# Decoder layer with self attention, cross attention and a top-two expert mixture

A Trainium2 kernel in raw Bass, and a series of changes to it. Each change is traced through the code, then its result is given.

The kernel runs 16 attention steps, eight for self attention and eight for cross attention, with one program per engine and hand-placed semaphores between them. The projections, gate scores and expert products use three passes over a high and a low plane, which ACT and DVE (or Pool) split from fp32. The 14 tiles of 128 tokens in `acc` are transposed on PE, scored by the gate, and scattered by Pool into `sorted_dram` by expert. PE then runs 35 expert tiles whose results ACT stores to `products_dram`, and Pool gathers them back into `gathered`. DVE combines the two gathered rows per token, prepares layer-norm statistics group by group over `M_GROUPS`, ACT applies them, and SP stores each group to `out`.

## The inputs

The reference program's inputs, by name, type and shape:

~~~text
x: float32 [8, 224, 512]
ctx_1024: float32 [8, 750, 512]
mask_BxSxS2_bf0: bool [8, 224, 750]
L0_attn_Wq: float32 [512, 512]
L0_attn_bq: float32 [512]
L0_attn_Wk: float32 [512, 512]
L0_attn_bk: float32 [512]
L0_attn_Wv: float32 [512, 512]
L0_attn_bv: float32 [512]
L0_attn_Wo: float32 [512, 512]
L0_attn_bo: float32 [512]
L0_attn_prior_lambda: float32 []
L0_xattn_Wq: float32 [512, 512]
L0_xattn_Wk: float32 [512, 512]
L0_xattn_Wv: float32 [512, 512]
L0_xattn_Wout: float32 [512, 512]
L0_xattn_b_out: float32 [512]
L0_ffn_We: float32 [8, 512, 512]
L0_ffn_be: float32 [8, 512]
L0_ffn_Wg: float32 [8, 512]
L0_ffn_bg: float32 [8]
~~~

## The kernel

This version passes the check below. Parts that the changes do not touch are left out, as marked.

~~~python
from contextlib import ExitStack
import concourse.bass as bass
from concourse import mybir
F32 = mybir.dt.float32
F32R = mybir.dt.float32r
I32 = mybir.dt.int32
U32 = mybir.dt.uint32
U8 = mybir.dt.uint8
BF16 = mybir.dt.bfloat16
ALU = mybir.AluOpType
ACT = mybir.ActivationFunctionType
B, S, D = 8, 224, 512
H, HD = 16, 32
NE, TOP = 8, 8
P = 128
KC = D // P
HC = P // HD
T = 112
NT = S // T
STEPS = 2 * B
TOKENS = B * S
MT = TOKENS // P
ST = 2 * TOKENS // P + NE - 1
EARLY = 8
GROUPS = ((0, EARLY), (EARLY, MT))
FOURS = ((0, 4), (4, 8), (8, 12), (12, 14))
LOADS = ((0, 4), (4, 8), (8, 10), (10, 12), (12, 14))
ROOT = float(HD) ** 0.5
SCALE = 1.0 / ROOT
EPS = 1e-5
MASKED = -1.0e30
LOWEST = -3.0e38
RSQRT_MAGIC = float(0x5F3759DF)
LT, LC, LV = 3, 4, 5
DRAIN = H + LV
P_RING = 4
TURN_SLOTS = {"self": {("x", 0): 0, ("x", 1): 1},
              "cross": {("c", 0): 0, ("c", 1): 1, ("x", 0): 1, ("x", 1): 2}}
OUT_SLOTS = (2, 5)
ATT_SLOT = (3, 5)
STACK_DMAS = 12
LN_OPS = 15
SELF_SLOT = {"k": 1, "q": 0, "v": 2, "o": 3}
CROSS_SLOT = {"k": 4, "q": 0, "v": 5, "o": 1}
EXPERT = 6
# ... lines 46 to 52 left out
JOBS = weight_jobs()
JOBS_AT = {}
# ... lines 55 to 105 left out
def schedule(nxt, with_output):
    slots, end = fill_slots(nxt, with_output) if nxt else last_fill_slots()
    assert not nxt or end[("p", 3)] == H - 1
    return slots, end
def leaves_at(end, n):
    return [fill for fill, slot in end.items() if slot == n]
def load_count(job):
    return sum(j[1:3] == JOBS[job][1:3] for j in JOBS[:job + 1])
def lo_count(job, eng):
    return sum(JOBS[m][3] == eng for m in range(job + 1))
def decoder_layer(nc, a, out):
    with ExitStack() as ctx:
        def sb(name, shape, dt=F32, stack=ctx):
            return stack.enter_context(nc.sbuf_tensor(name, shape, dt))
        def sem(name):
            return ctx.enter_context(nc.semaphore(name))
        x1_dram = nc.dram_tensor("x1_rows", (B, S, D), F32).ap()
        x2_dram = nc.dram_tensor("x2_rows", (B, S, D), F32).ap()
        sorted_dram = nc.dram_tensor("sorted_rows", (ST * P, D), F32).ap()
        products_dram = nc.dram_tensor("product_rows", (ST * P, D), F32).ap()
        raw_weights = {}
        def weight_slot(s, stack):
            with ExitStack() as raw:
                raw_weights[s] = sb(f"raw_weights{s}", [P, 2, KC, D], F32, raw)
            return sb(f"weights{s}", [P, 2, KC, D], F32R, stack)
# ... lines 131 to 221 left out
        def bank(name):
            return ctx.enter_context(nc.psum_tensor(name, [P, 512], F32))
# ... lines 224 to 267 left out
        def head(i, n):
            return i * H + n + 1
        def copies(i, n):
            if n < 0:
                i, n = i - 1, n + H
            if n % 4 == 3:
                return copied_act, i * (H // 4) + n // 4 + 1
            return copied_dve, i * (H - H // 4) + n - n // 4 + 1
# ... lines 276 to 281 left out
        def cross(kind):
            return kind == "cross"
        def key_tiles(kind, qt):
            return qt + 1 if cross(kind) else NT
        def turned_at(kind, qt, kt):
            if cross(kind) and kt == 1:
                return S
            return kt * S + qt * T
        def turned_cols(kind):
            return S + T if cross(kind) else NT * S
        def slots_of(kind):
            return CROSS_SLOT if cross(kind) else SELF_SLOT
        def sources(kind):
            return (src_x, src_c) if cross(kind) else (src_x, src_x)
        def projection_bias(kind, what, c):
            return qkv_bias[:, {"q": 0, "k": 1, "v": 2}[what], c:c + 1]
        FILLS = (("k", 0), ("q", 0), ("k", 1), ("q", 1))
        PLANE = {"q": 0, "k": 2}
        def three_passes(ps, stationary, moving):
            steps = [(sl, ml, c) for c in range(KC) for sl, ml in ((0, 0), (0, 1), (1, 0))]
            return [(ps, stationary(sl, c), moving(ml, c), n == 0, n == len(steps) - 1)
                    for n, (sl, ml, c) in enumerate(steps)]
        def run(matmuls):
            last = None
            for ps, lhs, rhs, first, end in matmuls:
                last = nc.tensor.matmul(ps, lhs, rhs, start=first, stop=end)
            return last
# ... lines 309 to 356 left out
        def value_fill(kind, t):
            w = weights[slots_of(kind)["v"]]
            src = sources(kind)[1]
            return three_passes(proj_bank[t][0:T, :], lambda hl, c: src[:, hl, c, t * T:t * T + T],
                                lambda hl, c: w[:, hl, c, :])
# ... lines 362 to 465 left out
        def act_split(act, dst_hi, ps, bias):
            if bias is None:
                return nc.scalar.activation(dst_hi, ps, ACT.Copy)
            return nc.scalar.activation(dst_hi, ps, ACT.Identity, bias=bias)
        def dve_split(dst_lo, ps, bias, src_hi):
            if bias is None:
                return nc.vector.tensor_tensor(dst_lo, ps, src_hi, ALU.subtract)
            return nc.vector.scalar_tensor_tensor(dst_lo, ps, bias, src_hi, ALU.add, ALU.subtract)
        def source_split(eng, s, kind, f, is_context, is_act):
# ... lines 475 to 478 left out
            if is_act:
                eng.wait_ge(full, j * 2 + f + 1)
                act_split(eng, dst[:, 0, 2 * f:2 * f + 2, :], ps, None).then_inc(hi_done, 1)
            else:
                eng.wait_ge(hi_done, j * 2 + f + 1)
                dve_split(dst[:, 1, 2 * f:2 * f + 2, :], ps, None, dst[:, 0, 2 * f:2 * f + 2, :]).then_inc(lo_done, 1)
        def projection_split(eng, s, kind, f, is_act):
            what, unit = FILLS[f]
# ... lines 487 to 522 left out
        def chunk_planes(slot, c):
            if slot >= EXPERT:
                e = slot - EXPERT
                return experts[:, e, 0, c, :], experts[:, e, 1, c, :], raw_experts[e][:, 1, c, :]
            return weights[slot][:, 0, c, :], weights[slot][:, 1, c, :], raw_weights[slot][:, 1, c, :]
        def chunk_hi(slot, c):
            hi, _, raw = chunk_planes(slot, c)
            nc.scalar.activation(hi, raw, ACT.Copy).then_inc(w_hi, 1)
        def chunk_lo(slot, c, which):
            hi, lo, raw = chunk_planes(slot, c)
            e = nc.vector if which == "dve" else nc.gpsimd
            e.tensor_tensor(lo, raw, hi, ALU.subtract).then_inc(w_lo[which], 1)
        def act_weight_hi(act, m):
            _, c, slot, _ = JOBS[m]
            if slot >= EXPERT:
                act.wait_ge(expert_in[slot - EXPERT], 16)
            else:
                act.wait_ge(raw_in[slot][c], 16 * load_count(m))
            chunk_hi(slot, c)
        def weight_lo(eng, m, which):
            _, c, slot, _ = JOBS[m]
            eng.wait_ge(w_hi, m + 1)
            chunk_lo(slot, c, which)
# ... lines 546 to 569 left out
        def fill_done(eng, i, nxt, what, f, is_act):
# ... lines 571 to 578 left out
            elif what == "l" and is_act:
                act_logits(eng, f)
        def act_norm_rows(act, i):
            act.wait_ge(ln_step, i * LN_OPS + LN_OPS)
            for t in range(NT):
                last = nc.scalar.activation(rows[:, t, :], rows[:, t, :], ACT.Identity,
                                            bias=neg_mean_rstd[:, t:t + 1], scale=rstd[:, t:t + 1])
            last.then_inc(rows_normed, 1)
# ... lines 587 to 630 left out
        def dve_keep_sum(dve, i, n):
            r = n % P_RING
            dve.wait_ge(exp_done, head(i, n))
            nc.vector.tensor_scalar(row_sum[:, r, :], row_sum[:, r, :], 0.5, None, ALU.max).then_inc(sum_kept, 1)
        def dve_recip(dve, i, kind, n):
            r = n % P_RING
# ... lines 637 to 641 left out
        def dve_add_rows(dve, i, t):
            if t == 0:
                dve.wait_ge(residual_ready, i + 1)
                if not (isinstance(i, int) and i == 0):
                    dve.wait_ge(rows_stored, i * 16)
            dve.wait_ge(o_full, i * 2 + t + 1)
            nc.vector.tensor_tensor(rows[:, t, :], proj_bank[t][0:T, :], residual[:, t, :],
                                    ALU.add).then_inc(rows_added, 1)
        def rsqrt_ops(var, mean, r, tmp, shift):
            v = nc.vector
            ops = [lambda: v.tensor_scalar(r.bitcast(I32), var.bitcast(I32), 1, None, ALU.logical_shift_right),
                   lambda: v.tensor_scalar(r.bitcast(I32), r.bitcast(I32), -1.0, RSQRT_MAGIC, ALU.mult, ALU.add)]
            for _ in range(3):
                ops += [lambda: v.tensor_tensor(tmp, r, r, ALU.mult),
                        lambda: v.scalar_tensor_tensor(tmp, tmp, -0.5, var, ALU.mult, ALU.mult),
                        lambda: v.scalar_tensor_tensor(r, tmp, 1.5, r, ALU.add, ALU.mult)]
            return ops + [lambda: v.scalar_tensor_tensor(shift, mean, -1.0, r, ALU.mult, ALU.mult)]
        def dve_ln_op(dve, i, k):
            if k == 0:
                dve.wait_ge(rows_added, i * 2 + 2)
                nc.vector.bn_stats(stats[:, 0, :], rows[:, 0, :])
                last = nc.vector.bn_stats(stats[:, 1, :], rows[:, 1, :])
            elif k == 1:
                wait_alone(dve, (ln_step, i * LN_OPS + k))
                nc.vector.bn_aggr(mean_var[:, 0, :], stats[:, 0, :])
                last = nc.vector.bn_aggr(mean_var[:, 1, :], stats[:, 1, :])
            elif k == 2:
                dve.wait_ge(ln_step, i * LN_OPS + k)
                last = nc.vector.tensor_scalar(var_eps[:, :], mean_var[:, :, 1], EPS, None, ALU.add)
            else:
                dve.wait_ge(ln_step, i * LN_OPS + k)
                last = rsqrt_ops(var_eps[:, :], mean_var[:, :, 0], rstd[:, :], newton[:, :],
                                 neg_mean_rstd[:, :])[k - 3]()
            last.then_inc(ln_step, 1)
        def dve_step(dve, i, kinds):
# ... lines 677 to 716 left out
            if not nxt:
                attended_split(dve, i, kind, 1, False)
        def pool_norm(pool, i, kind, n):
            r = n % P_RING
            pool.wait_ge(recip_ready, head(i, n))
            if cross(kind):
                for qt in range(NT):
# ... lines 724 to 730 left out
            last.then_inc(normed, 1)
        def pool_residual(pool, i, kind):
            pool.wait_ge(residual_in, i * 16 + 16)
            b = out_bias[:, 1 if cross(kind) else 0, :].rearrange("p (a b) -> p a b", a=1).broadcast_to((T, NT, D))
            nc.gpsimd.tensor_tensor(residual[:, :, :], residual[:, :, :], b, ALU.add).then_inc(residual_ready, 1)
        def pool_mask(pool, s):
            wait_alone(pool, (mask_in, (s - B) * 16 + 16), (biased, head(s - 1, 7)))
            nc.gpsimd.tensor_scalar(mask_bias[:, :, :], mask_u8[:, :, :], MASKED, None, ALU.mult).then_inc(bias_scaled, 1)
            wait_alone(pool, (bias_scaled, s - B + 1))
            nc.gpsimd.affine_select(out=mask_bias[:, :, :], in_=mask_bias[:, :, :], compare_op=ALU.is_ge,
                                    fill=MASKED, base=0, pattern=[[T, NT], [-1, S]],
                                    channel_multiplier=1).then_inc(bias_ready, 1)
        def pool_step(pool, i, kinds):
            before2, before, kind, nxt = kinds
            for n in range(H):
# ... lines 746 to 753 left out
        def load_matrix(sp, name):
            for matrix, c, slot, _ in JOBS:
                if matrix == name:
                    sp.dma_start(raw_weights[slot][:, 1, c, :], a[name][:, c, :]).then_inc(raw_in[slot][c], 16)
        def load_expert(sp, e):
            sp.dma_start(raw_experts[e][:, 1, :, :], a["experts"][e]).then_inc(expert_in[e], 16)
        def batch_rows(dram, b):
            return dram[b].rearrange("(t p) d -> p t d", p=T)
# ... lines 762 to 772 left out
        def load_residual(sp, i, kind):
            if not (isinstance(i, int) and i == 0):
                sp.wait_ge(rows_added, i * 2)
            src = batch_rows(x1_dram, i - B) if cross(kind) else batch_rows(a["x"], i)
            sp.dma_start(residual[:, :, :], src).then_inc(residual_in, 16)
        def load_mask(sp, s):
            if not (isinstance(s, int) and s == B):
                wait_alone(sp, (bias_scaled, s - B))
            sp.dma_start(mask_u8[:, :, :], a["mask"][s - B, 0:S, 0:S].rearrange("(t p) k -> p t k", p=T)).then_inc(mask_in, 16)
# ... lines 782 to 790 left out
        def store_rows(sp, i, kind):
            sp.wait_ge(rows_normed, i + 1)
            dst = batch_rows(x2_dram, i - B) if cross(kind) else batch_rows(x1_dram, i)
            sp.dma_start(dst, rows[:, :, :]).then_inc(rows_stored, 16)
        def place_values(sp, s, unit):
            used = [] if isinstance(s, int) and s == 0 else [(pv_done, head(s - 1, 8 * unit + 7))]
            wait_alone(sp, (v_copied, s * 2 + 2), *used)
            at = slice(unit * D // 2, (unit + 1) * D // 2)
            sp.dma_start(values[:, :, at], values_next[:, :, at]).then_inc(v_placed[unit], 16)
        def double_bias(sp, i):
            wait_alone(sp, (bias_ready, i - B + 1), (biased, i * H))
            sp.dma_start(late_bias[:, :, :], mask_bias[:, :, :]).then_inc(bias_doubled, 16)
# ... lines 803 to 815 left out
        def sp_step(sp, i, kinds, nxt2):
# ... lines 817 to 843 left out
            if isinstance(i, int) and i == STEPS - 2:
                sp.wait_ge(v_full, 2 * STEPS)
                sp.wait_ge(qk_full, 4 * STEPS - 1)
                load_tiles(sp, 0)
                load_tiles(sp, 1)
        def load_tiles(sp, n):
            lo, hi = LOADS[n]
            sp.wait_ge(rows_stored, 16 * (B + (hi * P + S - 1) // S))
            sp.dma_start(acc[:, lo:hi, :], x2_dram.rearrange("b s d -> (b s) d")[lo * P:hi * P, :].rearrange(
                "(t p) d -> p t d", p=P)).then_inc(acc_in[n], 16)
        def sp_experts(sp):
            load_residual(sp, STEPS - 1, "cross")
            store_rows(sp, STEPS - 2, "cross")
            load_tiles(sp, 3)
            first = TOKENS - S - 12 * P
            sp.dma_start(acc[0:first, 12, :], x2_dram[B - 2, S - first:S, :]).then_inc(acc_in[4], 16)
            sp.wait_ge(rows_normed, STEPS)
            for dst, src in ((acc[first:P, 12, :], rows[0:P - first, 0, :]), (acc[0:T - P + first, 13, :], rows[P - first:T, 0, :]),
                             (acc[T - P + first:P, 13, :], rows[:, 1, :])):
                sp.dma_start(dst, src).then_inc(acc_in[4], 16)
            sp.dma_start(tables_f[:, 0, :], a["before"]).then_inc(tables_in, 16)
            sp.dma_start(tables_f[:, 1, :], a["ones"]).then_inc(tables_in, 16)
            sp.dma_start(tile_iota[:, :], a["tile_iota"]).then_inc(tables_in, 16)
            for r in range(3):
                sp.dma_start(be_raw[r * NE:(r + 1) * NE, :], a["expert_bias"]).then_inc(be_in, 16)
            sp.wait_ge(o_full, 2 * STEPS)
            for e in range(2, 6):
                load_expert(sp, e)
# ... lines 872 to 878 left out
            sp.wait_ge(bias_full, MT)
            def load(j, s, wait=True):
                if wait:
                    sp.wait_ge(m_turned, MT + j - 1)
                sp.dma_start(rows_x[:, s, :], sorted_dram[bass.ds(j * P, P), :]).then_inc(rows_in[s], 16)
            load(0, 0, False)
            load(1, 1, False)
            with sp.Fori(1, ST // 2) as it:
                for s in range(2):
                    load(it * 2 + s, s)
            load(ST - 1, 0)
            for g, tiles in enumerate(M_GROUPS):
                sp.wait_ge(m_normed, g + 1)
                lo, hi = tiles
                sp.dma_start(out.rearrange("b s d -> (b s) d")[lo * P:hi * P, :].rearrange("(t p) d -> p t d", p=P),
                             acc[:, lo:hi, :]).then_inc(out_stored, 16)
            sp.wait_ge(out_stored, 16 * len(M_GROUPS))
        M_GROUPS = ((0, 4), (4, 8), (8, 12), (12, 14))
        M_LN = LN_OPS - 1
        LATE_JOBS = min(m for m, j in enumerate(JOBS) if j[0] == "e2")
        def tile_bank(t):
            return (proj_bank if t < EARLY else turn_bank)[t % 2]
        def pe_turn_tile(pe, t):
            for n, (lo, _) in enumerate(LOADS):
                if t == lo:
                    pe.wait_ge(acc_in[n], 64 if n == 4 else 16)
            if t < 2:
                pe.wait_ge(rows_added, 2 * (STEPS - 3) + t + 1)
            elif t in (EARLY, EARLY + 1):
                pe.wait_ge(*copies(STEPS - 1, H - 2 + t - EARLY))
            else:
                pe.wait_ge(m_lo, t - 1)
            for c in range(KC):
                last = nc.tensor.transpose(tile_bank(t)[:, c * P:c * P + P], acc[:, t, c * P:c * P + P], ident[:, :])
            last.then_inc(m_turned, 1)
        def pe_logits(pe, g):
            lo, hi = FOURS[g]
            pe.wait_ge(m_lo, hi)
            if g == 0:
                pe.wait_ge(gate_lo, 1)
            pe.wait_ge(rows_added, 2 * (STEPS - 2 if g < 2 else STEPS - 1) + g % 2 + 1)
            run(three_passes(proj_bank[g % 2][0:NE, 0:(hi - lo) * P], lambda hl, c: gate_w[:, hl, c, :],
                             lambda hl, c: x2t[:, lo % EARLY:lo % EARLY + hi - lo, hl, c, :])).then_inc(logits_full, 1)
        def pe_turn_logits(pe, group):
            pe.wait_ge(logits_copied, 2 * group + 2)
            lo, hi = GROUPS[group]
            for t in range(lo, hi):
                last = nc.tensor.transpose(proj_bank[0][:, (t - lo) * NE:(t - lo) * NE + NE],
                                           logits_t[:, t * P:t * P + P], ident[0:NE, 0:NE])
            last.then_inc(logits_turned, 1)
        def pe_last_output(pe, half):
            for h in (2 * half, 2 * half + 1):
                for m in range(6):
                    pe_output_piece(pe, STEPS - 1, "cross", h, m, (logits_added, 1 - h))
        def pe_experts(pe):
            pe_last_output(pe, 0)
            for t in (EARLY, EARLY + 1):
                pe_turn_tile(pe, t)
            pe_last_output(pe, 1)
            for g in (2, 3):
                for t in range(*LOADS[g + 1]):
                    pe_turn_tile(pe, t)
                pe_logits(pe, g)
            pe_turn_logits(pe, 1)
            pe.wait_ge(biased, head(STEPS - 1, H - 1))
            pe.wait_ge(chosen_ready, 2)
            cols = MT * NE
            nc.tensor.matmul(score_bank[0][:, 0:cols], before[:, :], chosen[:, :], start=True, stop=False)
            for t in range(1, MT):
                nc.tensor.matmul(score_bank[0][:, t * NE:cols], ones[:, :], chosen[:, 0:cols - t * NE],
                                 start=False, stop=t == MT - 1)
            for t in range(MT):
                last = nc.tensor.matmul(score_bank[0][:, cols:cols + NE], ones[:, :], chosen[:, t * NE:t * NE + NE],
                                        start=t == 0, stop=t == MT - 1)
            last.then_inc(ranked, 1)
            pe.wait_ge(gates_done, 2)
            for f, (lo, hi) in enumerate(FOURS):
                if f >= 2:
# ... lines 957 to 964 left out
            for t in range(MT):
                if t >= 2:
                    pe.wait_ge(bias_added, t - 1)
                nc.tensor.matmul(proj_bank[t % 2][:, :], gates_t[:, t * P:t * P + P], be_stack[:, :],
                                 start=True, stop=True).then_inc(bias_full, 1)
            pe.wait_ge(bias_added, MT)
            pe.wait_ge(w_lo["dve"], lo_count(len(JOBS) - 1, "dve"))
            pe.wait_ge(w_lo["pool"], lo_count(len(JOBS) - 1, "pool"))
            pe.wait_ge(ends_ready, 1)
            def turn(j, s):
                pe.wait_ge(rows_in[s], j * 8 + (16 - 8 * s))
                pe.wait_ge(m_lo, MT + j - 1)
                for c in range(KC):
                    last = nc.tensor.transpose(turn_bank[s][:, c * P:c * P + P], rows_x[:, s, c * P:c * P + P], ident[:, :])
                last.then_inc(m_turned, 1)
            def product(j, s):
                e = pe.value_load(expert_of[0:1, bass.ds(j, 1)], min_val=0, max_val=NE - 1)
                pe.wait_ge(m_lo, MT + j + 1)
                if not isinstance(j, int) or j >= 2:
                    pe.wait_ge(y_copied, j - 1)
                run(three_passes(proj_bank[s][:, :], lambda hl, c: xt[:, s, hl, c, :],
                                 lambda hl, c: experts[:, bass.ds(e, 1), hl, c, :])).then_inc(product_full, 1)
            turn(0, 0)
            for j in range(2):
                turn(j + 1, 1 - j)
                product(j, j)
            with pe.Fori(1, ST // 2) as it:
                for s in range(2):
                    turn(it * 2 + s + 1, 1 - s)
                    product(it * 2 + s, s)
            product(ST - 1, 0)
        def tile_split(eng, t, is_act):
            ps = tile_bank(t)[:, :].rearrange("p (c n) -> p c n", c=KC)
            if is_act:
                if t == 0:
                    eng.wait_ge(stacked[1], 16 * STACK_DMAS * STEPS)
                eng.wait_ge(m_turned, t + 1)
                nc.scalar.activation(x2t[:, t % EARLY, 0, :, :], ps, ACT.Copy).then_inc(m_hi, 1)
            else:
                eng.wait_ge(m_hi, t + 1)
                nc.vector.tensor_tensor(x2t[:, t % EARLY, 1, :, :], ps, x2t[:, t % EARLY, 0, :, :], ALU.subtract).then_inc(m_lo, 1)
        def act_logits(act, g):
            lo, hi = FOURS[g]
            act.wait_ge(logits_full, g + 1)
            nc.scalar.activation(logits_t[:, lo * P:hi * P], proj_bank[g % 2][0:NE, 0:(hi - lo) * P],
                                 ACT.Copy).then_inc(logits_copied, 1)
        def act_pair_exp(act, group):
            lo, hi = GROUPS[group]
            act.wait_ge(pair_diff, group + 1)
            nc.scalar.activation(pair_w[:, 1, lo:hi], pair_w[:, 0, lo:hi], ACT.Exp).then_inc(pair_exp, 1)
        def act_experts(act):
            for t in (EARLY, EARLY + 1):
                tile_split(act, t, True)
            act_pair_exp(act, 0)
            act_norm_rows(act, STEPS - 1)
            for g in (2, 3):
                for t in range(*LOADS[g + 1]):
                    tile_split(act, t, True)
                act_logits(act, g)
            for m in range(LATE_JOBS, LATE_JOBS + 8):
                act_weight_hi(act, m)
            act_pair_exp(act, 1)
            for f, (lo, hi) in enumerate(FOURS):
                act.wait_ge(gates_turned, f + 1)
                nc.scalar.activation(gates_t[:, lo * P:hi * P], turn_bank[f % 2][0:3 * NE, 0:(hi - lo) * P],
                                     ACT.Copy).then_inc(gates_copied, 1)
            for m in range(LATE_JOBS + 8, len(JOBS)):
                act_weight_hi(act, m)
            def hi(j, s):
                act.wait_ge(m_turned, MT + j + 1)
                if not isinstance(j, int) or j >= 2:
                    act.wait_ge(product_full, j - 1)
                nc.scalar.activation(xt[:, s, 0, :, :], turn_bank[s][:, :].rearrange("p (c n) -> p c n", c=KC),
                                     ACT.Copy).then_inc(m_hi, 1)
            def copy(j, s):
                act.wait_ge(product_full, j + 1)
                if not isinstance(j, int) or j >= 2:
                    act.wait_ge(y_stored[s], j * 8 - 8 * s)
                nc.scalar.activation(y_out[:, s, :], proj_bank[s][:, :], ACT.Copy).then_inc(y_copied, 1)
                act.wait_ge(y_copied, j + 1)
                act.dma_start(products_dram[bass.ds(j * P, P), :], y_out[:, s, :]).then_inc(y_stored[s], 16)
            hi(0, 0)
            for j in range(2):
                hi(j + 1, 1 - j)
                copy(j, j)
            with act.Fori(1, ST // 2) as it:
                for s in range(2):
                    hi(it * 2 + s + 1, 1 - s)
                    copy(it * 2 + s, s)
            copy(ST - 1, 0)
            for g, (lo, hi) in enumerate(M_GROUPS):
                act.wait_ge(m_ln, (g + 1) * M_LN)
                for t in range(lo, hi):
                    last = nc.scalar.activation(acc[:, t, :], acc[:, t, :], ACT.Identity,
                                                bias=m_shift[:, t:t + 1], scale=m_rstd[:, t:t + 1])
                last.then_inc(m_normed, 1)
        def pool_experts(pool):
            pool.wait_ge(filler_in, 16 * (B - 1))
            pool.wait_ge(placed, 1)
            for n in range(len(LOADS)):
                pool.wait_ge(acc_in[n], 64 if n == 4 else 16)
            for t in range(MT):
                for k in range(2):
                    at = k * MT + t
                    nc.gpsimd.indirect_dma_start(sorted_dram[:, :], bass.IndirectOffsetOnAxis(ap=place[:, at:at + 1], axis=0),
                                                 acc[:, t, :], None).then_inc(scattered[t], 16)
            pool.wait_ge(product_full, ST)
            for s in range(2):
                pool.wait_ge(y_stored[s], 16 * ((ST + 1 - s) // 2))
            for t in range(MT):
                for k in range(2):
                    at = k * MT + t
                    nc.gpsimd.indirect_dma_start(gathered[:, t, k, :], None, products_dram[:, :],
                                                 bass.IndirectOffsetOnAxis(ap=place[:, at:at + 1], axis=0)).then_inc(gathered_in[t], 16)
        def gate_logits(dve, group):
            lo, hi = GROUPS[group]
            dve.wait_ge(logits_turned, group + 1)
            nc.vector.tensor_tensor(
                logits[:, lo:hi, :], proj_bank[0][:, 0:(hi - lo) * NE].rearrange("p (t e) -> p t e", e=NE),
                gate_bias[:, :].rearrange("p (a e) -> p a e", a=1).broadcast_to((P, hi - lo, NE)),
                ALU.add).then_inc(logits_added, 1)
        def dve_experts(dve):
            links = [0]
            def link(instruction):
                links[0] += 1
                instruction.then_inc(gate_step, 1)
                dve.wait_ge(gate_step, links[0])
            def spread(x, tiles):
                return x.rearrange("p (a b) -> p a b", b=1).broadcast_to((P, tiles.stop - tiles.start, NE))
            def gate_first(g):
                tiles = slice(*GROUPS[g])
                dve.wait_ge(logits_added, g + 1)
                for t in range(*GROUPS[g]):
                    last = nc.vector.max(top[:, t, :], logits[:, t, :])
                link(last)
                nc.vector.tensor_tensor(pair_w[:, 0, tiles], top[:, tiles, 1], top[:, tiles, 0],
                                        ALU.subtract).then_inc(pair_diff, 1)
                for t in range(*GROUPS[g]):
                    last = nc.vector.max_index(top_at[:, t, :], top[:, t, :], logits[:, t, :])
                link(last)
                link(nc.vector.tensor_copy(top_f[:, tiles, :], top_at[:, tiles, 0:2]))
                every = iota[:, :].rearrange("p (a e) -> p a e", a=1).broadcast_to((P, tiles.stop - tiles.start, NE))
                for k in range(2):
                    last = nc.vector.tensor_tensor(hot[:, k, tiles, :], every, spread(top_f[:, tiles, k], tiles), ALU.is_equal)
                link(last)
                nc.vector.tensor_tensor(chosen[:, tiles.start * NE:tiles.stop * NE].rearrange("p (t e) -> p t e", e=NE),
                                        hot[:, 0, tiles, :], hot[:, 1, tiles, :], ALU.add).then_inc(chosen_ready, 1)
            def gate_second(g):
                tiles = slice(*GROUPS[g])
                dve.wait_ge(pair_exp, g + 1)
                link(nc.vector.tensor_scalar(pair_w[:, 3, tiles], pair_w[:, 1, tiles], 1.0, None, ALU.add))
                link(nc.vector.reciprocal(pair_w[:, 2, tiles], pair_w[:, 3, tiles]))
                link(nc.vector.tensor_tensor(pair_w[:, 3, tiles], pair_w[:, 1, tiles], pair_w[:, 2, tiles], ALU.mult))
                for k in range(2):
                    last = nc.vector.tensor_tensor(weighted[:, k, tiles, :], hot[:, k, tiles, :],
                                                   spread(pair_w[:, 2 + k, tiles], tiles), ALU.mult)
                link(last)
                link(nc.vector.tensor_tensor(gates[:, tiles, :], weighted[:, 0, tiles, :], weighted[:, 1, tiles, :], ALU.add))
                nc.vector.tensor_copy(gate_hl[:, tiles, 0:NE], gates[:, tiles, :])
                link(nc.vector.tensor_copy(gate_hl[:, tiles, 2 * NE:3 * NE], gates[:, tiles, :]))
                nc.vector.tensor_tensor(gate_hl[:, tiles, NE:2 * NE], gates[:, tiles, :], gate_hl[:, tiles, 0:NE],
                                        ALU.subtract).then_inc(gates_done, 1)
            def stack_biases():
                dve.wait_ge(be_in, 48)
                nc.vector.tensor_copy(be_lo[:, :], be_raw[:, :]).then_inc(be_step, 1)
                dve.wait_ge(be_step, 1)
                nc.vector.tensor_copy(be_stack[:, :], be_lo[:, :]).then_inc(be_step, 1)
                dve.wait_ge(be_step, 2)
                nc.vector.tensor_tensor(be_lo[:, :], be_raw[:, :], be_stack[:, :], ALU.subtract).then_inc(be_step, 1)
            def find_places():
                cols = MT * NE
                dve.wait_ge(ranked, 1)
                for n in range(2):
                    nc.vector.memset(ends[n][:, 0:NE], 0.0)
                link(nc.vector.tensor_scalar(whole[:, :], score_bank[0][:, cols:cols + NE], float(P - 1), None, ALU.add))
                link(nc.vector.tensor_scalar(whole[:, :], whole[:, :], 7, None, ALU.logical_shift_right))
                link(nc.vector.tensor_copy(ends[0][:, NE:], whole[:, :]))
                for n in range(3):
                    src, dst, shift = ends[n % 2], ends[1 - n % 2], 1 << n
                    link(nc.vector.tensor_tensor(dst[:, NE:], src[:, NE:], src[:, NE - shift:2 * NE - shift], ALU.add))
                link(nc.vector.tensor_scalar(ends[0][:, NE:], ends[1][:, NE - 1:2 * NE - 1], float(P), None, ALU.mult))
                link(nc.vector.tensor_tensor(
                    place_of[:, :].rearrange("p (t e) -> p t e", e=NE), score_bank[0][:, 0:cols].rearrange("p (t e) -> p t e", e=NE),
                    ends[0][:, NE:].rearrange("p (a e) -> p a e", a=1).broadcast_to((P, MT, NE)), ALU.add))
                for k in range(2):
                    last = nc.vector.tensor_tensor(weighted[:, k, :, :], hot[:, k, :, :],
                                                   place_of[:, :].rearrange("p (t e) -> p t e", e=NE), ALU.mult)
                link(last)
                link(nc.vector.tensor_reduce(place_f[:, :], weighted[:, :, :, :].rearrange("p k t e -> p (k t) e"),
                                             mybir.AxisListType.X, ALU.add))
                nc.vector.tensor_copy(place[:, :], place_f[:, :]).then_inc(placed, 1)
                link(nc.vector.tensor_tensor(
                    ended[:, :, :], ends[1][0:1, NE:].rearrange("p (a e) -> p a e", a=1).broadcast_to((1, ST, NE)),
                    tile_iota[:, :].rearrange("p (a b) -> p a b", b=1).broadcast_to((1, ST, NE)), ALU.is_le))
                link(nc.vector.tensor_reduce(expert_f[:, :], ended[:, :, :], mybir.AxisListType.X, ALU.add))
                nc.vector.tensor_scalar(expert_of[:, :], expert_f[:, :], float(NE - 1), None, ALU.min).then_inc(ends_ready, 1)
            for t in (EARLY, EARLY + 1):
                tile_split(dve, t, False)
            gate_first(0)
            gate_second(0)
            for t in range(NT):
                dve_add_rows(dve, STEPS - 1, t)
            for k in range(LN_OPS):
                dve_ln_op(dve, STEPS - 1, k)
            for g in (2, 3):
                for t in range(*LOADS[g + 1]):
                    tile_split(dve, t, False)
            stack_biases()
            dve.wait_ge(tables_in, 48)
            link(nc.vector.tensor_copy(before[:, :], tables_f[:, 0, :]))
            link(nc.vector.tensor_copy(ones[:, :], tables_f[:, 1, :]))
            gate_logits(dve, 1)
            gate_first(1)
            find_places()
            gate_second(1)
            for m in range(LATE_JOBS, LATE_JOBS + 8):
                weight_lo(dve, m, "dve")
            for t in range(MT):
                dve.wait_ge(bias_full, t + 1)
                dve.wait_ge(scattered[t], 32)
                nc.vector.tensor_tensor(acc[:, t, :], proj_bank[t % 2][:, :], acc[:, t, :], ALU.add).then_inc(bias_added, 1)
                if LATE_JOBS + 8 + t < len(JOBS):
                    weight_lo(dve, LATE_JOBS + 8 + t, "dve")
            for m in range(LATE_JOBS + 8 + MT, len(JOBS)):
                weight_lo(dve, m, "dve")
            def lo(j, s):
                dve.wait_ge(m_hi, MT + j + 1)
                nc.vector.tensor_tensor(xt[:, s, 1, :, :], turn_bank[s][:, :].rearrange("p (c n) -> p c n", c=KC),
                                        xt[:, s, 0, :, :], ALU.subtract).then_inc(m_lo, 1)
            for j in range(2):
                lo(j, j)
            with dve.Fori(1, ST // 2) as it:
                for s in range(2):
                    lo(it * 2 + s, s)
            lo(ST - 1, 0)
            steps = [0]
            def ln_link(instruction):
                steps[0] += 1
                instruction.then_inc(m_ln, 1)
                dve.wait_ge(m_ln, steps[0])
            chain = []
            def some_links(n):
                for _ in range(min(n, len(chain))):
                    chain.pop(0)()
            def group_chain(lo, hi):
                def aggregate():
                    dve.wait_ge(m_measured, hi)
                    for u in range(lo, hi):
                        last = nc.vector.bn_aggr(m_mean_var[:, u, :], m_stats[:, u, :])
                    return last
                ops = [aggregate, lambda: nc.vector.tensor_scalar(m_var[:, lo:hi], m_mean_var[:, lo:hi, 1], EPS, None, ALU.add),
                       *rsqrt_ops(m_var[:, lo:hi], m_mean_var[:, lo:hi, 0], m_rstd[:, lo:hi],
                                  m_newton[:, lo:hi], m_shift[:, lo:hi])]
                return [lambda op=op: ln_link(op()) for op in ops]
            for t0 in range(0, MT, 2):
                for k in range(2):
                    for t in (t0, t0 + 1):
                        if k == 0:
                            dve.wait_ge(gathered_in[t], 32)
                            dve.wait_ge(bias_added, MT)
                        else:
                            dve.wait_ge(added, 2 * t0 + t - t0 + 1)
                        nc.vector.scalar_tensor_tensor(acc[:, t, :], gathered[:, t, k, :], pair_w[:, 2 + k, t:t + 1],
                                                       acc[:, t, :], ALU.mult, ALU.add).then_inc(added, 1)
                        some_links(2)
                for t in (t0, t0 + 1):
                    dve.wait_ge(added, 2 * t0 + 3 + t - t0)
                    nc.vector.bn_stats(m_stats[:, t, :], acc[:, t, :]).then_inc(m_measured, 1)
                    some_links(2)
                for lo, hi in M_GROUPS:
                    if t0 + 2 == hi:
                        some_links(len(chain))
                        chain += group_chain(lo, hi)
            some_links(len(chain))
        block = ctx.enter_context(nc.Block())
        def steps(engine, step):
            s, c = "self", "cross"
            step(0, (None, None, s, s), s)
            step(1, (None, s, s, s), s)
            step(2, (s, s, s, s), s)
            with engine.Fori(3, B - 2) as i:
                step(i, (s, s, s, s), s)
            step(B - 2, (s, s, s, s), c)
            step(B - 1, (s, s, s, c), c)
            step(B, (s, s, c, c), c)
            step(B + 1, (s, c, c, c), c)
            with engine.Fori(B + 2, STEPS - 2) as i:
                step(i, (c, c, c, c), c)
            step(STEPS - 2, (c, c, c, c), None)
            step(STEPS - 1, (c, c, c, None), None)
        @block.sync
        def _(sp):
            load_sources(sp, 0, "self", True)
            sp.dma_start(ident[:, :], a["ident"]).then_inc(ident_in, 16)
            load_matrix(sp, "self_k")
# ... lines 1260 to 1269 left out
            sp.dma_start(iota[:, :], a["iota"].rearrange("(a d) -> a d", a=1).broadcast_to((P, NE))).then_inc(gate_in, 16)
            load_sources(sp, 1, "self", False)
            stack_unit(sp, 0, 0)
            load_matrix(sp, "self_o")
            place_values(sp, 0, 0)
            steps(sp, lambda i, kinds, nxt2: sp_step(sp, i, kinds, nxt2))
            sp_experts(sp)
        @block.gpsimd
        def _(pool):
            pool.wait_ge(consts_in, 16 * 7)
            nc.gpsimd.tensor_scalar(late_bias[:, :, :], late_bias[:, :, :], lam[:, 0:1], ROOT, ALU.mult, ALU.mult).then_inc(prior_ready, 1)
            steps(pool, lambda i, kinds, nxt2: pool_step(pool, i, kinds))
            pool_residual(pool, STEPS - 1, "cross")
            pool_experts(pool)
# ... lines 1284 to 1334 left out
def kernel(**inputs):
# ... lines 1336 to 1338 left out
    def chunks(w):
        return np.ascontiguousarray(np.asarray(w).T.reshape(KC, P, -1).transpose(1, 0, 2))
    def columns(b):
        return np.ascontiguousarray(np.asarray(b).reshape(KC, P).T)
# ... lines 1343 to 1360 left out
    for name, value in arrays.items():
        value = np.ascontiguousarray(value)
        named[f"in_{name}"] = value
        aps[name] = nc.dram_tensor(f"in_{name}", value.shape, mybir.dt.from_np(value.dtype), kind="ExternalInput").ap()
    out = nc.dram_tensor("out_rows", (B, S, D), F32, kind="ExternalOutput").ap()
# ... lines 1366 to 1369 left out
~~~

## The check

Each version is built for the chip and then run in the instruction-level simulator with its race detector on. The run must end, and the outputs must be finite and agree with the reference within bounds. A version can fail by a data race (a PSUM bank conflict among them), a semaphore race, a deadlock, NaN or inf, wrong values, a read of memory that it has not written, or a refusal by the build. The simulator fills memory that was never written with NaN and refuses most reads of bytes that still belong to an earlier tile.

## Change 1, to the kernel above

This one passes the check and is taken as given; some later changes start from it.

~~~diff
--- before.py
+++ after.py
@@ -935,10 +935,12 @@
             for t in (EARLY, EARLY + 1):
                 pe_turn_tile(pe, t)
             pe_last_output(pe, 1)
-            for g in (2, 3):
-                for t in range(*LOADS[g + 1]):
-                    pe_turn_tile(pe, t)
-                pe_logits(pe, g)
+            for t in range(*LOADS[3]):
+                pe_turn_tile(pe, t)
+            pe_logits(pe, 2)
+            for t in range(*LOADS[4]):
+                pe_turn_tile(pe, t)
+            pe_logits(pe, 3)
             pe_turn_logits(pe, 1)
             pe.wait_ge(biased, head(STEPS - 1, H - 1))
             pe.wait_ge(chosen_ready, 2)
@@ -1013,14 +1015,14 @@
             act.wait_ge(pair_diff, group + 1)
             nc.scalar.activation(pair_w[:, 1, lo:hi], pair_w[:, 0, lo:hi], ACT.Exp).then_inc(pair_exp, 1)
         def act_experts(act):
-            for t in (EARLY, EARLY + 1):
+            for t in range(EARLY, 12):
                 tile_split(act, t, True)
+            act_norm_rows(act, STEPS - 1)
+            act_logits(act, 2)
             act_pair_exp(act, 0)
-            act_norm_rows(act, STEPS - 1)
-            for g in (2, 3):
-                for t in range(*LOADS[g + 1]):
-                    tile_split(act, t, True)
-                act_logits(act, g)
+            for t in range(12, MT):
+                tile_split(act, t, True)
+            act_logits(act, 3)
             for m in range(LATE_JOBS, LATE_JOBS + 8):
                 act_weight_hi(act, m)
             act_pair_exp(act, 1)
@@ -1062,12 +1064,13 @@
             pool.wait_ge(filler_in, 16 * (B - 1))
             pool.wait_ge(placed, 1)
             for n in range(len(LOADS)):
-                pool.wait_ge(acc_in[n], 64 if n == 4 else 16)
+                pool.wait_ge(acc_in[n], 16)
             for t in range(MT):
                 for k in range(2):
                     at = k * MT + t
                     nc.gpsimd.indirect_dma_start(sorted_dram[:, :], bass.IndirectOffsetOnAxis(ap=place[:, at:at + 1], axis=0),
                                                  acc[:, t, :], None).then_inc(scattered[t], 16)
+            pool.wait_ge(m_turned, MT + ST)
             pool.wait_ge(product_full, ST)
             for s in range(2):
                 pool.wait_ge(y_stored[s], 16 * ((ST + 1 - s) // 2))
@@ -1160,23 +1163,24 @@
                 nc.vector.tensor_scalar(expert_of[:, :], expert_f[:, :], float(NE - 1), None, ALU.min).then_inc(ends_ready, 1)
             for t in (EARLY, EARLY + 1):
                 tile_split(dve, t, False)
-            gate_first(0)
-            gate_second(0)
             for t in range(NT):
                 dve_add_rows(dve, STEPS - 1, t)
             for k in range(LN_OPS):
                 dve_ln_op(dve, STEPS - 1, k)
-            for g in (2, 3):
-                for t in range(*LOADS[g + 1]):
-                    tile_split(dve, t, False)
-            stack_biases()
+                if k in (1, 3):
+                    tile_split(dve, EARLY + 2 + k // 2, False)
+            gate_first(0)
             dve.wait_ge(tables_in, 48)
             link(nc.vector.tensor_copy(before[:, :], tables_f[:, 0, :]))
             link(nc.vector.tensor_copy(ones[:, :], tables_f[:, 1, :]))
+            for t in range(12, MT):
+                tile_split(dve, t, False)
+            gate_second(0)
             gate_logits(dve, 1)
             gate_first(1)
             find_places()
             gate_second(1)
+            stack_biases()
             for m in range(LATE_JOBS, LATE_JOBS + 8):
                 weight_lo(dve, m, "dve")
             for t in range(MT):
@@ -1198,10 +1202,11 @@
                     lo(it * 2 + s, s)
             lo(ST - 1, 0)
             steps = [0]
-            def ln_link(instruction):
+            def ln_link(op):
+                if steps[0]:
+                    dve.wait_ge(m_ln, steps[0])
+                op().then_inc(m_ln, 1)
                 steps[0] += 1
-                instruction.then_inc(m_ln, 1)
-                dve.wait_ge(m_ln, steps[0])
             chain = []
             def some_links(n):
                 for _ in range(min(n, len(chain))):
@@ -1215,7 +1220,7 @@
                 ops = [aggregate, lambda: nc.vector.tensor_scalar(m_var[:, lo:hi], m_mean_var[:, lo:hi, 1], EPS, None, ALU.add),
                        *rsqrt_ops(m_var[:, lo:hi], m_mean_var[:, lo:hi, 0], m_rstd[:, lo:hi],
                                   m_newton[:, lo:hi], m_shift[:, lo:hi])]
-                return [lambda op=op: ln_link(op()) for op in ops]
+                return [lambda op=op: ln_link(op) for op in ops]
             for t0 in range(0, MT, 2):
                 for k in range(2):
                     for t in (t0, t0 + 1):
~~~

## Change 2, on top of change 1

~~~diff
--- before.py
+++ after.py
@@ -893,7 +893,7 @@
                 sp.dma_start(out.rearrange("b s d -> (b s) d")[lo * P:hi * P, :].rearrange("(t p) d -> p t d", p=P),
                              acc[:, lo:hi, :]).then_inc(out_stored, 16)
             sp.wait_ge(out_stored, 16 * len(M_GROUPS))
-        M_GROUPS = ((0, 4), (4, 8), (8, 12), (12, 14))
+        M_GROUPS = ((0, 6), (6, 12), (12, 14))
         M_LN = LN_OPS - 1
         LATE_JOBS = min(m for m, j in enumerate(JOBS) if j[0] == "e2")
         def tile_bank(t):
~~~

The change regroups the final normalisation and output stores from four groups of tiles to three by redefining `M_GROUPS`. Two things are to be checked: whether `m_ln` reaches `(g + 1) * M_LN` only after group `g` has its `m_rstd` and `m_shift`, and whether every `hi` in `M_GROUPS` is met by `t0 + 2 == hi` in the DVE loop.

`group_chain` returns 14 links: the aggregate, the `EPS` addition and 12 from `rsqrt_ops`. `M_LN = LN_OPS - 1` is also 14. `ln_link` waits for `m_ln` at `steps[0]` before each operation after the first, so a count of 14 means the first chain is complete, including its last link, which writes `m_shift`. The chains enter one list in group order, so 28 and 42 close the second and third groups. ACT's thresholds `(g + 1) * M_LN` are 14, 28 and 42, and its slices of `m_rstd` and `m_shift` come from the same bounds.

`for t0 in range(0, MT, 2)` gives `t0 + 2` the values 2, 4, up to 14. The bounds 6, 12 and 14 are all among them, at `t0` 4, 10 and 12. Each trip offers six calls of `some_links(2)`, so the first chain drains over `t0` 6 and 8. The second runs 12 links at `t0` 12 and its last two before the third is queued. The closing `some_links(len(chain))` issues the final 14, and 42 is reached.

Verdict: it passes the check.

Result: the version passed the check.

## Change 3, on top of change 1

~~~diff
--- before.py
+++ after.py
@@ -893,7 +893,7 @@
                 sp.dma_start(out.rearrange("b s d -> (b s) d")[lo * P:hi * P, :].rearrange("(t p) d -> p t d", p=P),
                              acc[:, lo:hi, :]).then_inc(out_stored, 16)
             sp.wait_ge(out_stored, 16 * len(M_GROUPS))
-        M_GROUPS = ((0, 4), (4, 8), (8, 12), (12, 14))
+        M_GROUPS = ((0, 6), (6, 10), (10, 14))
         M_LN = LN_OPS - 1
         LATE_JOBS = min(m for m, j in enumerate(JOBS) if j[0] == "e2")
         def tile_bank(t):
@@ -1064,13 +1064,12 @@
             pool.wait_ge(filler_in, 16 * (B - 1))
             pool.wait_ge(placed, 1)
             for n in range(len(LOADS)):
-                pool.wait_ge(acc_in[n], 16)
+                pool.wait_ge(acc_in[n], 64 if n == 4 else 16)
             for t in range(MT):
                 for k in range(2):
                     at = k * MT + t
                     nc.gpsimd.indirect_dma_start(sorted_dram[:, :], bass.IndirectOffsetOnAxis(ap=place[:, at:at + 1], axis=0),
                                                  acc[:, t, :], None).then_inc(scattered[t], 16)
-            pool.wait_ge(m_turned, MT + ST)
             pool.wait_ge(product_full, ST)
             for s in range(2):
                 pool.wait_ge(y_stored[s], 16 * ((ST + 1 - s) // 2))
~~~

The change regroups the final tiles into three groups, restores the threshold of 64 on `acc_in[4]` in `pool_experts`, and removes the Pool queue's wait on `m_turned`. Two things are to be checked: whether `product_full` and `y_stored` alone order the gathers into `gathered` after all earlier work they depend on, and whether every `hi` in `M_GROUPS` is met by `t0 + 2 == hi`.

`product(ST - 1, 0)` waits for `m_lo` at 14 + 35 = 49. The 49th `m_lo` comes from `lo(ST - 1, 0)`, which waits for `m_hi` 49, and that comes from ACT's `hi`, which waits for `m_turned` 49. `product_full` at `ST` therefore already implies the removed threshold `MT + ST`. The stores to `products_dram` number 18 on `y_stored[0]` and 17 on `y_stored[1]`, and Pool asks for 16 * 18 and 16 * 17, which is every store. `place` was covered by `placed` earlier on the same queue, and all 35 tiles of rows exist when a gather starts. The threshold of 64 on `acc_in[4]` equals its four loads at 16 each.

`t0 + 2` takes the even values 2 to 14, and the bounds 6, 10 and 14 are among them. Each match queues 14 links. Six `some_links(2)` calls per trip drain the first chain over `t0` 6 and 8 and the second over 10 and 12. The final call issues the third, so `m_ln` reaches 42, which is ACT's last threshold.

Verdict: it passes the check.

Result: the version passed the check.

## Change 4, on top of change 3

~~~diff
--- before.py
+++ after.py
@@ -893,7 +893,7 @@
                 sp.dma_start(out.rearrange("b s d -> (b s) d")[lo * P:hi * P, :].rearrange("(t p) d -> p t d", p=P),
                              acc[:, lo:hi, :]).then_inc(out_stored, 16)
             sp.wait_ge(out_stored, 16 * len(M_GROUPS))
-        M_GROUPS = ((0, 6), (6, 10), (10, 14))
+        M_GROUPS = ((0, 4), (4, 8), (8, 12), (12, 14))
         M_LN = LN_OPS - 1
         LATE_JOBS = min(m for m, j in enumerate(JOBS) if j[0] == "e2")
         def tile_bank(t):
~~~

The change redefines `M_GROUPS` from three groups of tiles to four, with bounds at 4, 8, 12 and 14. Two things are to be checked: whether every group's `group_chain` is queued and drained so that `m_ln` reaches `(g + 1) * M_LN`, and whether each store to `out` reads only tiles of `acc` that `m_normed` covers.

`t0 + 2` runs over 2, 4, up to 14, and the bounds 4, 8, 12 and 14 all occur, at `t0` 2, 6, 10 and 12. Each match adds 14 links, equal to `M_LN`. A trip issues four combines and two `bn_stats`, each followed by `some_links(2)`, so it can drain 12. The first chain drains over `t0` 4 and 6 and the second over 8 and 10. The third runs 12 at `t0` 12 and its last two before the fourth is queued, and the closing `some_links(len(chain))` issues that one. The total is 56, and ACT asks for 14, 28, 42 and 56 in group order.

SP and ACT walk the same `M_GROUPS`. ACT normalises `acc[:, t, :]` for each `t` in `range(lo, hi)` and attaches one `m_normed` increment to the last activation. The Trainium skill's PSUM page states that the ScalarE queue is strict FIFO, so that increment stands for the whole group. SP waits for `g + 1` and stores exactly `acc[:, lo:hi, :]`, so each store reads only normalised tiles.

Verdict: it passes the check.

Result: the version passed the check.

## Change 5, on top of change 3

~~~diff
--- before.py
+++ after.py
@@ -893,7 +893,7 @@
                 sp.dma_start(out.rearrange("b s d -> (b s) d")[lo * P:hi * P, :].rearrange("(t p) d -> p t d", p=P),
                              acc[:, lo:hi, :]).then_inc(out_stored, 16)
             sp.wait_ge(out_stored, 16 * len(M_GROUPS))
-        M_GROUPS = ((0, 6), (6, 10), (10, 14))
+        M_GROUPS = ((0, 6), (6, 11), (11, 14))
         M_LN = LN_OPS - 1
         LATE_JOBS = min(m for m, j in enumerate(JOBS) if j[0] == "e2")
         def tile_bank(t):
~~~

The change moves the boundary between the second and third groups of `M_GROUPS` from tile 10 to tile 11. Two things are to be checked: whether each store to `out` reads only tiles of `acc` that `m_normed` covers, and whether `t0 + 2 == hi` holds once for every group so that `m_ln` reaches each ACT threshold.

SP and ACT both walk `M_GROUPS`, and SP waits for `m_normed` at `g + 1` before it stores `acc[:, lo:hi, :]`. The bounds on the two sides agree, so the stores themselves are ordered behind ACT's group.

`for t0 in range(0, MT, 2)` makes `t0 + 2` take only 2, 4, 6, 8, 10, 12 and 14. The bound 6 matches at `t0` 4 and 14 matches at `t0` 12, but 11 is odd and never matches. No `group_chain(6, 11)` is queued, so no link writes `m_rstd` or `m_shift` in columns 6 to 10. The chains that do run are those of (0, 6) and (11, 14), 14 links each, which bring `m_ln` to 28.

ACT's wait for group 1 is `m_ln` at 2 * 14 = 28, and the chain of tiles 11 to 13 satisfies it. ACT then starts at `t` = 6 with `bias=m_shift[:, t:t + 1]`, a column never written. A second fault follows: group 2 waits for 42, which nothing can reach, but that wait stands behind these activations on the ACT queue.

Verdict: it reads memory that it has not written, or goes out of bounds.

Result: the version read memory that it had not written, or went out of bounds.

~~~text
RuntimeError: Attempt to read data for sbuf tensor m_shift (id: 103) accessed memory that's uninitialized
~~~

## Change 6, on top of change 2

~~~diff
--- before.py
+++ after.py
@@ -893,7 +893,7 @@
                 sp.dma_start(out.rearrange("b s d -> (b s) d")[lo * P:hi * P, :].rearrange("(t p) d -> p t d", p=P),
                              acc[:, lo:hi, :]).then_inc(out_stored, 16)
             sp.wait_ge(out_stored, 16 * len(M_GROUPS))
-        M_GROUPS = ((0, 6), (6, 12), (12, 14))
+        M_GROUPS = ((0, 6), (6, 10), (10, 14))
         M_LN = LN_OPS - 1
         LATE_JOBS = min(m for m, j in enumerate(JOBS) if j[0] == "e2")
         def tile_bank(t):
~~~

The change moves the boundary between the second and third groups of `M_GROUPS` from tile 12 to tile 10. Two things are to be checked: whether `t0 + 2 == hi` queues a `group_chain` for every group, and whether the last group's links are all issued so that `m_ln` reaches `3 * M_LN` after its `m_shift` is written.

The loop variable `t0` takes 0, 2, up to 12, so `t0 + 2` takes every even value from 2 to 14. The bounds 6, 10 and 14 are all even and match at `t0` 4, 8 and 12. Each match runs `chain += group_chain(lo, hi)` once, giving three chains of 14 links: the aggregate, the `EPS` addition and 12 operations of `rsqrt_ops`.

Each trip calls `some_links(2)` six times. The first chain runs 12 links at `t0` 6 and 2 at `t0` 8, before the second is queued. The second runs 12 at `t0` 10 and 2 at `t0` 12, before the third is queued. The call `some_links(len(chain))` after the loop issues all 14 of the third, whose aggregate waits for `m_measured` 14, the number of `bn_stats` issued. `ln_link` makes every operation wait for the count of the one before, and the last operation of a chain writes `m_shift`. The count 42 is raised by that write for tiles 10 to 13, so ACT's wait for `3 * M_LN` passes only after it.

Verdict: it passes the check.

Result: the version passed the check.

## Change 7, to the kernel above

~~~diff
--- before.py
+++ after.py
@@ -1170,11 +1170,11 @@
                 for t in range(*LOADS[g + 1]):
                     tile_split(dve, t, False)
             stack_biases()
-            dve.wait_ge(tables_in, 48)
-            link(nc.vector.tensor_copy(before[:, :], tables_f[:, 0, :]))
-            link(nc.vector.tensor_copy(ones[:, :], tables_f[:, 1, :]))
             gate_logits(dve, 1)
             gate_first(1)
+            dve.wait_ge(gate_step, links[0])
+            dve.wait_ge(tables_in, 48)
+            nc.vector.memset(m_newton[:, :], 0.0).then_inc(chosen_ready, 1)
             find_places()
             gate_second(1)
             for m in range(LATE_JOBS, LATE_JOBS + 8):
@@ -1202,40 +1202,25 @@
                 steps[0] += 1
                 instruction.then_inc(m_ln, 1)
                 dve.wait_ge(m_ln, steps[0])
-            chain = []
-            def some_links(n):
-                for _ in range(min(n, len(chain))):
-                    chain.pop(0)()
-            def group_chain(lo, hi):
-                def aggregate():
-                    dve.wait_ge(m_measured, hi)
-                    for u in range(lo, hi):
-                        last = nc.vector.bn_aggr(m_mean_var[:, u, :], m_stats[:, u, :])
-                    return last
-                ops = [aggregate, lambda: nc.vector.tensor_scalar(m_var[:, lo:hi], m_mean_var[:, lo:hi, 1], EPS, None, ALU.add),
-                       *rsqrt_ops(m_var[:, lo:hi], m_mean_var[:, lo:hi, 0], m_rstd[:, lo:hi],
-                                  m_newton[:, lo:hi], m_shift[:, lo:hi])]
-                return [lambda op=op: ln_link(op()) for op in ops]
-            for t0 in range(0, MT, 2):
+            for t in range(MT):
+                dve.wait_ge(gathered_in[t % 2], 32 * (t // 2 + 1))
+                if t == 0:
+                    dve.wait_ge(bias_added, MT)
                 for k in range(2):
-                    for t in (t0, t0 + 1):
-                        if k == 0:
-                            dve.wait_ge(gathered_in[t], 32)
-                            dve.wait_ge(bias_added, MT)
-                        else:
-                            dve.wait_ge(added, 2 * t0 + t - t0 + 1)
-                        nc.vector.scalar_tensor_tensor(acc[:, t, :], gathered[:, t, k, :], pair_w[:, 2 + k, t:t + 1],
-                                                       acc[:, t, :], ALU.mult, ALU.add).then_inc(added, 1)
-                        some_links(2)
-                for t in (t0, t0 + 1):
-                    dve.wait_ge(added, 2 * t0 + 3 + t - t0)
-                    nc.vector.bn_stats(m_stats[:, t, :], acc[:, t, :]).then_inc(m_measured, 1)
-                    some_links(2)
+                    nc.vector.scalar_tensor_tensor(acc[:, t, :], gathered[:, t % 2, k, :], pair_w[:, 2 + k, t:t + 1],
+                                                   acc[:, t, :], ALU.mult, ALU.add).then_inc(added, 1)
+                    dve.wait_ge(added, 2 * t + k + 1)
+                nc.vector.bn_stats(m_stats[:, t, :], acc[:, t, :]).then_inc(m_measured, 1)
                 for lo, hi in M_GROUPS:
-                    if t0 + 2 == hi:
-                        some_links(len(chain))
-                        chain += group_chain(lo, hi)
-            some_links(len(chain))
+                    if t == hi - 1:
+                        dve.wait_ge(m_measured, hi)
+                        for u in range(lo, hi):
+                            last = nc.vector.bn_aggr(m_mean_var[:, u, :], m_stats[:, u, :])
+                        ln_link(last)
+                        ln_link(nc.vector.tensor_scalar(m_var[:, lo:hi], m_mean_var[:, lo:hi, 1], EPS, None, ALU.add))
+                        for op in rsqrt_ops(m_var[:, lo:hi], m_mean_var[:, lo:hi, 0], m_rstd[:, lo:hi],
+                                            m_newton[:, lo:hi], m_shift[:, lo:hi]):
+                            ln_link(op())
         block = ctx.enter_context(nc.Block())
         def steps(engine, step):
             s, c = "self", "cross"
~~~

The change replaces the DVE copies into `before` and `ones` with a memset of `m_newton`, and rewrites the final combine as a per-tile loop indexing `gathered` and `gathered_in` by `t % 2`. Two things are to be checked: whether `before` and `ones` are written before the ranking matmuls read them, and whether the `gathered_in` thresholds and `gathered` slots match what `pool_experts` produces.

The ranking matmuls on PE read `before[:, :]` as stationary operand, then `ones[:, :]`. In the version it starts from, DVE filled them from `tables_f` with `link(nc.vector.tensor_copy(before[:, :], tables_f[:, 0, :]))` and its twin, ahead of `gate_first(1)`. The diff deletes both copies. What it adds is a memset of `m_newton`, which writes neither table, and SP's `tables_in` loads land in `tables_f` and `tile_iota`. PE waits for `chosen_ready` 2, and `gate_first(0)` and `gate_first(1)` raise it to that without the memset. The first ranking matmul then starts and reads `before` with nothing in it, so the ranks have no defined value.

Pool writes `gathered[:, t, k, :]` and adds 32 to `gathered_in[t]` for each tile. The new loop waits for `gathered_in[t % 2]` at `32 * (t // 2 + 1)`. At `t` = 2 that is 64 on a semaphore that receives 32, a second fault that would stop DVE. It lies behind the first, because Pool scatters and gathers only after `placed`, which `find_places` raises after `ranked`.

Verdict: it reads memory that it has not written, or goes out of bounds.

Result: the version read memory that it had not written, or went out of bounds.

~~~text
RuntimeError: Attempt to read data for sbuf tensor before (id: 94) accessed memory that's uninitialized
~~~
